# A change to a kernel

A Trainium2 kernel in raw Bass. Each change is traced through the code before it is run; then its result is given, and at the end why.

## The inputs

From the reference program:

~~~python
kernel_name = 'mk_sandwich_d1_jaxref_r8_e0248d'
_drawn_inputs = setup_inputs
def setup_inputs(seed: int=0):
    np.random.seed(seed)
    _w = jnp.asarray
    def _L0_attn_setup():
        import jax, jax.numpy as jnp
        import numpy as np
        B, T, C = (4, 512, 128)
        key = jax.random.key(seed)
        ks = jax.random.split(key, 6)
        s = 1.0 / np.sqrt(C)
        x = jax.random.normal(ks[0], (B, T, C), dtype=jnp.float32)
        Wi = jax.random.uniform(ks[1], (C, C), jnp.float32, -s, s)
        bi = jax.random.uniform(ks[2], (C,), jnp.float32, -s, s)
        Wr = jax.random.uniform(ks[3], (C, C), jnp.float32, -s, s)
        br = jax.random.uniform(ks[4], (C,), jnp.float32, -s, s)
        cap_lambda = jax.random.uniform(ks[5], (1,), jnp.float32, 0.9, 0.999)
        return {'x': x, 'Wi': Wi, 'bi': bi, 'Wr': Wr, 'br': br, 'cap_lambda': cap_lambda}
    _L0_attn_in = _L0_attn_setup()
    def _L0_ffn_setup():
        import jax, jax.numpy as jnp
        import numpy as np
        E = 32
        K = 4
        H = 128
        I = 96
        ROUTED_SCALING_FACTOR = 1.0
        key = jax.random.key(seed)
        k0, k1, k2, k3, k4, k5 = jax.random.split(key, 6)
        return {'hidden_states': jax.random.normal(k0, (1, 256, H), jnp.float32), 'gate_w': jax.random.normal(k1, (E, H), jnp.float32) * 0.02, 'w1': jax.random.normal(k2, (E, H, I), jnp.float32) * 0.02, 'w3': jax.random.normal(k3, (E, H, I), jnp.float32) * 0.02, 'w2': jax.random.normal(k4, (E, I, H), jnp.float32) * 0.02, 'e_bias': jax.random.normal(k5, (E,), jnp.float32) * 0.02}
    _L0_ffn_in = _L0_ffn_setup()
    _d = {'L0_attn_x': _L0_attn_in['x'], 'L0_attn_Wi': _L0_attn_in['Wi'], 'L0_attn_bi': _L0_attn_in['bi'], 'L0_attn_Wr': _L0_attn_in['Wr'], 'L0_attn_br': _L0_attn_in['br'], 'L0_attn_cap_lambda': _L0_attn_in['cap_lambda'], 'L0_ffn_gate_w': _L0_ffn_in['gate_w'], 'L0_ffn_w1': _L0_ffn_in['w1'], 'L0_ffn_w3': _L0_ffn_in['w3'], 'L0_ffn_w2': _L0_ffn_in['w2'], 'L0_ffn_e_bias': _L0_ffn_in['e_bias']}
    _x0 = _d['L0_attn_x']
    _d['L0_attn_x'] = jax.random.normal(jax.random.fold_in(jax.random.key(seed), 1), (16, 256, 128), dtype=_x0.dtype)
    del _x0
    return _d
def setup_inputs(seed=0):
    import zlib
    import numpy as np
    out = dict(_drawn_inputs(seed))
    spreads = {}
    factors = {'L0_attn_br': 4.451}
    for name, (base, spread) in spreads.items():
        noise = np.random.default_rng([zlib.crc32(name.encode()), seed]).standard_normal(out[name].shape)
        drawn = base * np.exp(spread * noise) if base else spread * noise
        out[name] = jnp.asarray(drawn.astype(out[name].dtype))
    for name, factor in factors.items():
        out[name] = (out[name] * factor).astype(out[name].dtype)
    return out
~~~

## The kernel

This version passes the check below. Parts that the changes do not touch are left out, as marked.

~~~python
from contextlib import ExitStack
import concourse.bass as bass
# ... lines 3 to 9 stand in the diff
U32 = mybir.dt.uint32
I32 = mybir.dt.int32
P = 128
EPS = 1e-5
K = 4
GT = 4
HALVES = 2
SLOTS = 4
DVE_TABLES = 26
def sandwich_kernel(nc: bass.Bass, x, Wi, bi, Wr, br, cap, gate_w, w1, w3, w2, e_bias, out, xs, ys):
    B, T, C = x.shape
    E, _, I = w1.shape
    TILES = B * T // P
    G = TILES // GT
    GH = G // HALVES
# ... lines 25 to 28 left out
    MAX_BLOCKS = ys[0].shape[0] // P
# ... lines 30 to 32 left out
    with ExitStack() as ctx:
        def sb(name, shape, dt=F32):
            return ctx.enter_context(nc.sbuf_tensor(name, shape, dt))
        def sem(name):
            return ctx.enter_context(nc.semaphore(name))
        bank = [ctx.enter_context(nc.psum_tensor(f"bank{i}", [P, 512], F32)) for i in range(8)]
        ps_xnT, ps_zi, ps_zr, ps_h, ps_x2T, ps_logit, ps_pos = bank[:7]
        ps_setup = bank[7]
        ps_xbT, ps_gu, ps_aT, ps_y = (bank[2 * i:2 * i + 2] for i in range(4))
        wi_raw, wr_raw, gate_raw = sb("wi_raw", [P, C]), sb("wr_raw", [P, C]), sb("gate_raw", [E, C])
# ... lines 43 to 50 stand in the diff
        ebias = sb("ebias", [P, E])
        ident = sb("ident", [P, P])
        before = sb("before", [P, P], BF16)
        ones = sb("ones", [P, P], BF16)
# ... lines 55 to 88 left out
        xb = sb("xb", [P, SLOTS, C])
        xbT_h, xbT_l = sb("xbT_h", [C, 2, 2, P], F16), sb("xbT_l", [C, 2, 2, P], F16)
        act_t, silu2, act_a = (sb(n, [P, 2, 2, I]) for n in ("act_t", "silu2", "act_a"))
        act_h, act_l = sb("act_h", [P, 2, 2, I], F16), sb("act_l", [P, 2, 2, I], F16)
        aT, yb = sb("aT", [I, 2, 2, 2, P], F16), sb("yb", [P, 2, 2, C])
        yk = [sb(f"yk{h}", [P, TH, K, C]) for h in range(HALVES)]
        w13_raw = yk[1][:].rearrange("p t k c -> p (t k c)")[:, 0:E * 2 * I].rearrange("p (e w i) -> p e w i", e=E, w=2)
# ... lines 96 to 102 stand in the diff
        v_var1, a_std1, v_rstd1, v_shift1, a_xn, pe_xnT, a_xnT, pe_z, a_t, a_at, a_at2, a_gate = (sem(n) for n in (
            "v_var1", "a_std1", "v_rstd1", "v_shift1", "a_xn", "pe_xnT", "a_xnT", "pe_z", "a_t", "a_at", "a_at2", "a_gate"))
        v_gated, v_gx, v_scan, pe_h = (sem(n) for n in ("v_gated", "v_gx", "v_scan", "pe_h"))
        v_sth, v_varh, a_stdh, v_rstdh, v_shifth, a_hn, v_x1, v_st2, v_var2, a_std2, v_st1 = (sem(n) for n in (
            "v_sth", "v_varh", "a_stdh", "v_rstdh", "v_shifth", "a_hn", "v_x1", "v_st2", "v_var2", "a_std2", "v_st1"))
        v_rstd2, v_shift2, a_xn2, pe_x2T, a_x2T, a_x2c, pe_logit, a_th = (sem(n) for n in (
            "v_rstd2", "v_shift2", "a_xn2", "pe_x2T", "a_x2T", "a_x2c", "pe_logit", "a_th"))
        v_biased, v_top, v_top_i, v_top_f, v_hot, v_mask, v_add4, v_seen = (sem(n) for n in (
            "v_biased", "v_top", "v_top_i", "v_top_f", "v_hot", "v_mask", "v_add4", "v_seen"))
        v_chosen, v_wsel, v_wscore, v_wsum, v_winv, v_wt = (sem(n) for n in (
            "v_chosen", "v_wsel", "v_wscore", "v_wsum", "v_winv", "v_wt"))
        pe_pos, v_pos, v_picked, v_rowf, v_row = (sem(n) for n in ("pe_pos", "v_pos", "v_picked", "v_rowf", "v_row"))
        l_act, l_tab, l_mix = (sem(n) for n in ("l_act", "l_tab", "l_mix"))
        s_scat = [sem(f"s_scat{h}") for h in range(HALVES)]
        v_pack = sem("v_pack")
        pe_cnt, v_tcol, pe_tab, v_tab = sem("pe_cnt"), sem("v_tcol"), sem("pe_tab"), sem("v_tab")
        s_fill = [sem(f"s_fill{h}") for h in range(HALVES)]
        s_tail = [sem(f"s_tail{h}") for h in range(HALVES)]
        s_xb = [[sem(f"s_xb{h}_{u}") for u in range(SLOTS)] for h in range(HALVES)]
        s_ys = [[sem(f"s_ys{h}_{p}") for p in range(2)] for h in range(HALVES)]
        b_xT, b_xh, b_xl, b_gu, b_tanh, b_silu, b_act, b_ah, b_al, b_aT, b_aTc, b_y, b_yc = (
            [sem(f"{n}{h}") for h in range(HALVES)] for n in (
                "b_xT", "b_xh", "b_xl", "b_gu", "b_tanh", "b_silu", "b_act", "b_ah", "b_al", "b_aT", "b_aTc", "b_y", "b_yc"))
        v_wmax, pe_wmax, v_wrow, pe_wrow, v_wscale, a_wh, v_wl = (sem(n) for n in (
            "v_wmax", "pe_wmax", "v_wrow", "pe_wrow", "v_wscale", "a_wh", "v_wl"))
        s_yk = [sem(f"s_yk{g}") for g in range(G)]
        c_ve, c_std, c_rstd, s_fin, c_fin = (sem(n) for n in ("c_ve", "c_std", "c_rstd", "s_fin", "c_fin"))
        s_out = sem("s_out")
# ... lines 131 to 138 left out
        def steps_value(eng, h):
            eng.wait_ge(v_tab, h + 1)
            return eng.value_load(steps_of[h][0:1, 0:1], min_val=TH * K // SLOTS - 3, max_val=MAX_BLOCKS // SLOTS - 3)
        def rows_loader(eng, name, n):
            regs = [eng.alloc_register(f"{name}{i}") for i in range(n)]
            def load(table, at, top):
                eng.load(regs, table[0:1, bass.ds(at, n)])
# ... lines 146 to 149 left out
        def zero_tails(eng, load_four, h):
            eng.wait_ge(v_tab, h + 1)
            with eng.Fori(0, E // 4) as e:
                for r in load_four(tail_of[h], e * 4, E * REGION - P):
                    eng.dma_start(xs[h][bass.ds(r, P), :], zeros[:]).then_inc(s_tail[h], 16)
        block = ctx.enter_context(nc.Block())
        @block.sync
        def _(sp):
            sp.dma_start(x_sb[:, 0:GT, :], x_rows[:, 0:GT, :]).then_inc(s_x, 16)
            sp.dma_start(wi_raw[:], Wi).then_inc(s_wmix, 16)
            sp.dma_start(wr_raw[:], Wr).then_inc(s_wmix, 16)
            sp.dma_start(gate_raw[:], gate_w).then_inc(s_wmix, 16)
            with nc.allow_non_contiguous_dma(reason="one bias per channel"):
                sp.dma_start(bias_i[:], bi.rearrange("(p a) -> p a", a=1)).then_inc(s_small, 16)
                sp.dma_start(bias_r[:], br.rearrange("(p a) -> p a", a=1)).then_inc(s_small, 16)
                sp.dma_start(decay[:, 0:1], cap.rearrange("(a b) -> a b", a=1).to_broadcast([P, 1])).then_inc(s_small, 16)
                sp.dma_start(ebias[:], e_bias.rearrange("(a b) -> a b", a=1).to_broadcast([P, E])).then_inc(s_small, 16)
            for g in range(1, G):
                sp.wait_ge(s_x, 16 * g)
                sp.dma_start(x_sb[:, g * GT:(g + 1) * GT, :], x_rows[:, g * GT:(g + 1) * GT, :]).then_inc(s_x, 16)
            sp.wait_ge(s_const, 2)
            for h in range(HALVES):
                sp.dma_start(xs[h][E * REGION:E * REGION + SLOTS * P, :].rearrange("(n p) c -> p n c", p=P),
                             zeros[:].unsqueeze(1).to_broadcast([P, SLOTS, C])).then_inc(s_fill[h], 16)
                sp.dma_start(ys[h].rearrange("(n p) c -> p n c", p=P)[:, TH * K:, :],
                             zeros[:].unsqueeze(1).to_broadcast([P, MAX_BLOCKS - TH * K, C])).then_inc(s_fill[h], 16)
            four = rows_loader(sp, "row", SLOTS)
            def blocks(h, most_before):
                sp.wait_ge(s_fill[h], 32)
                sp.wait_ge(s_tail[h], 16 * E)
                sp.wait_ge(s_scat[h], 16 * TH * K)
                most = steps_value(sp, h)
# ... lines 182 to 211 stand in the diff
            for h in range(HALVES):
                most_before = blocks(h, most_before)
            for h in range(HALVES):
                for g in range(h * GH, h * GH + GH):
                    sp.wait_ge(c_fin, g + 1)
                    sp.dma_start(out_rows[:, g * GT:(g + 1) * GT, :], x_sb[:, g * GT:(g + 1) * GT, :]).then_inc(s_out, 16)
            sp.wait_ge(s_out, 16 * G)
        @block.gpsimd
        def _(pool):
            pool.memset(zeros[:], 0.0).then_inc(s_const, 1)
            pool.memset(ident[:], 0.0).then_inc(s_z0, 1)
# ... lines 223 to 228 left out
            pool.memset(wmax[:], 0.0)
# ... lines 230 to 233 left out
            pool.affine_select(out=ident[:], in_=ident[:], compare_op=ALU.not_equal, fill=1.0, base=0,
# ... lines 235 to 237 left out
            for h in range(HALVES):
                for g in range(h * GH, h * GH + GH):
                    pool.wait_ge(v_row, g + 1)
                    pool.wait_ge(a_x2c, g + 1)
                    for j in range(GT):
                        for k in range(K):
                            pool.indirect_dma_start(
                                out=xs[h], out_offset=bass.IndirectOffsetOnAxis(
                                    ap=row_xs[:, (g * GT + j) * K + k:(g * GT + j) * K + k + 1], axis=0),
                                in_=xn2_all[:, g * GT + j, :],
                                in_offset=None).then_inc(s_scat[h], 16)
                if h:
                    zero_tails(pool, rows_loader(pool, "tail", 4), h)
            for h in range(HALVES):
# ... lines 252 to 258 stand in the diff
                        for k in range(K):
                            pool.indirect_dma_start(
                                out=yk[h][:, g * GT + j - h * TH, k, :], out_offset=None, in_=ys[h],
                                in_offset=bass.IndirectOffsetOnAxis(ap=row_ys[:, (g * GT + j) * K + k:(g * GT + j) * K + k + 1], axis=0),
                            ).then_inc(s_yk[g], 16)
        @block.scalar
# ... lines 265 to 273 stand in the diff
            act.wait_ge(l_act, 2)
            act.activation(decay[:, 3:4], decay[:, 2:3], ACT.Ln, bias=1.0).then_inc(s_decay, 1)
            act.mul(bias_i[:], bias_i[:], 0.5)
            act.mul(bias_r[:], bias_r[:], 0.5).then_inc(s_bias, 1)
# ... lines 278 to 280 left out
            def norm(out, source, rstd, shift):
                for j in range(GT):
                    ins = act.activation(out[:, j, :], source(j), ACT.Identity, bias=shift[:, j:j + 1], scale=rstd[:, j:j + 1])
                return ins
            def norm_first(g):
                act.wait_ge(v_shift1, g + 1)
                ge(act, pe_xnT, g)
                norm(xn, lambda j: x_sb[:, bass.ds(g * GT + j, 1), :].rearrange("p a c -> p (a c)"),
                     rstd1, shift1).then_inc(a_xn, 1)
            def copy_first(g):
# ... lines 291 to 293 left out
                act.copy(xnT[:], ps_xnT[:]).then_inc(a_xnT, 1)
            def gates(g):
                act.wait_ge(pe_z, g + 1)
                act.activation(ti[:], ps_zi[:], ACT.Tanh, bias=bias_i[:], scale=0.5)
                act.activation(tr[:], ps_zr[:], ACT.Tanh, bias=bias_r[:], scale=0.5).then_inc(a_t, 1)
                act.wait_ge(a_t, g + 1)
                ge(act, v_scan, g)
                act.activation(at[:], tr[:], ACT.Exp, bias=decay[:, 5:6], scale=decay[:, 5:6]).then_inc(a_at, 1)
# ... lines 302 to 306 left out
            def root(g):
                act.wait_ge(a_at2, g + 1)
                act.activation(bq[:], at2[:], ACT.Sqrt, bias=decay[:, 4:5], scale=-0.25).then_inc(a_gate, 1)
# ... lines 310 to 318 left out
            def norm_second(g):
# ... lines 320 to 322 left out
                norm(xn2, lambda j: x_sb[:, bass.ds(g * GT + j, 1), :].rearrange("p a c -> p (a c)"),
                     rstd2, shift2).then_inc(a_xn2, 1)
            def copy_second(g):
                act.wait_ge(pe_x2T, g + 1)
                ge(act, pe_logit, g)
                act.copy(xn2T[:], ps_x2T[:]).then_inc(a_x2T, 1)
            def keep_second(g):
                act.wait_ge(a_xn2, g + 1)
                act.copy(xn2_all[:, bass.ds(g * GT, GT), :], xn2[:]).then_inc(a_x2c, 1)
            def scores(g):
                act.wait_ge(pe_logit, g + 1)
                ge(act, v_chosen, g)
                act.activation(th[:].rearrange("p j e -> p (j e)"), ps_logit[:, 0:GT * E], ACT.Tanh,
                               scale=0.5).then_inc(a_th, 1)
            def step(s, mix, nxt, old, sec, rt):
                if rt:
                    scores(s - 3)
                if mix:
                    gates(s)
                if nxt:
                    std_first(s + 1)
                if mix:
                    root(s)
                if old:
                    std_mixed(s - 1)
                if sec:
                    std_second(s - 2)
                    norm_second(s - 2)
                if old:
                    norm_mixed(s - 1)
                if nxt:
                    norm_first(s + 1)
                if sec:
                    copy_second(s - 2)
                if nxt:
                    copy_first(s + 1)
                if sec:
                    keep_second(s - 2)
            std_first(0)
            norm_first(0)
# ... lines 363 to 375 stand in the diff
                    wait_apart(act, b_y[h - 1], most_before * 2 + 6)
                most_before = most
# ... lines 378 to 383 stand in the diff
                            act.wait_ge(b_y[h], t - 5)
                        act.copy(aT[:, p, :, :, :].rearrange("i b f t -> i (b f t)"),
                                 ps_aT[p][0:I, :].bitcast(F16)[:, 0:4 * P]).then_inc(b_aTc[h], 1)
# ... lines 387 to 395 stand in the diff
                            "t (b w i) -> t b w i", b=2, w=2)[:, :, 0, :], ACT.Tanh, scale=wscale[:, 2:3]).then_inc(b_tanh[h], 1)
                for t in range(6):
                    slot(t, t % 2, stages(t))
# ... lines 399 to 405 stand in the diff
                act.activation(std3[:, g % 2, :], mv3[:, g % 2, :, 1], ACT.Sqrt, bias=eps_c[:]).then_inc(c_std, 1)
        @block.vector
        def _(dve):
            def bn(source, st):
# ... lines 410 to 416 left out
            def x_tile(g):
                return lambda j: x_sb[:, bass.ds(g * GT + j, 1), :].rearrange("p a c -> p (a c)")
            def stats_first(g):
                wait_apart(dve, s_x, 16 * (g + 1))
# ... lines 421 to 428 left out
            def shift(g, v_rstd, r, mv, out, v_shift):
                dve.wait_ge(v_rstd, g + 1)
                dve.scalar_tensor_tensor(out=out[:], in0=mv[:, :, 0], scalar=-1.0, in1=r[:],
                                         op0=ALU.mult, op1=ALU.mult).then_inc(v_shift, 1)
            def recur(g):
                dve.wait_ge(a_gate, g + 1)
                dve.scalar_tensor_tensor(out=gated[:], in0=ti[:], scalar=1.0, in1=xnT[:],
                                         op0=ALU.add, op1=ALU.mult).then_inc(v_gated, 1)
                dve.wait_ge(v_gated, g + 1)
                dve.tensor_tensor(gx[:], bq[:], gated[:], ALU.mult).then_inc(v_gx, 1)
            def scan(g):
                dve.wait_ge(v_gx, g + 1)
                ge(dve, pe_h, g)
                for t in range(0, GC, SEQ):
                    ins = dve.tensor_tensor_scan(hT[:, t:t + SEQ], at[:, t:t + SEQ], gx[:, t:t + SEQ], 0.0,
                                                 ALU.mult, ALU.add)
                ins.then_inc(v_scan, 1)
            def add_mixed(g):
                dve.wait_ge(a_hn, g + 1)
                dve.tensor_tensor(x_sb[:, bass.ds(g * GT, GT), :], x_sb[:, bass.ds(g * GT, GT), :], hn[:],
                                  ALU.add).then_inc(v_x1, 1)
            def choose(g):
                dve.wait_ge(a_th, g + 1)
                dve.scalar_tensor_tensor(out=biased[:], in0=th[:], scalar=0.5,
                                         in1=ebias_half[:].unsqueeze(1).to_broadcast([P, GT, E]),
                                         op0=ALU.mult, op1=ALU.add).then_inc(v_biased, 1)
# ... lines 455 to 464 left out
            def one_hot(g):
                dve.wait_ge(v_top_f, g + 1)
                dve.tensor_tensor(hot_all[:, bass.ds(g * GT, GT), :, :],
                                  iota_e[:].unsqueeze(1).unsqueeze(1).to_broadcast([P, GT, K, E]),
                                  top_f[:].unsqueeze(3).to_broadcast([P, GT, K, E]), ALU.is_equal).then_inc(v_hot, 1)
            def masks(g):
                wait_apart(dve, v_hot, g + 1)
                ge(dve, pe_pos, g)
                with nc.allow_low_precision(reason="a mask of zeros and ones"):
                    dve.tensor_reduce(mask[:], hot_all[:, bass.ds(g * GT, GT), :, :].rearrange("p j k e -> p j e k"),
                                      AX_X, ALU.add).then_inc(v_mask, 1)
            def weights_chosen(g):
                dve.tensor_tensor(chosen[:], hot_all[:, bass.ds(g * GT, GT), :, :],
                                  th[:].unsqueeze(2).to_broadcast([P, GT, K, E]), ALU.mult).then_inc(v_chosen, 1)
            def count(g, reset=0):
                dve.wait_ge(v_mask, g + 1)
                dve.tensor_reduce(add4[:], mask[:].rearrange("p j e -> p e j"), AX_X, ALU.add).then_inc(v_add4, 1)
                dve.wait_ge(v_chosen, g + 1)
                dve.tensor_reduce(wsel[:], chosen[:], AX_X, ALU.add).then_inc(v_wsel, 1)
# ... lines 484 to 487 left out
                with nc.allow_low_precision(reason="counts of at most 16"):
                    dve.tensor_tensor(seen[:], seen[:], add4[:], ALU.add).then_inc(v_seen, 1)
            def rows(g):
                dve.wait_ge(v_pos, g + 1)
                dve.tensor_tensor(picked[:], hot_all[:, bass.ds(g * GT, GT), :, :],
                                  pos[:].unsqueeze(2).to_broadcast([P, GT, K, E]), ALU.mult).then_inc(v_picked, 1)
                dve.wait_ge(v_wsel, g + 1)
                dve.tensor_scalar(wscore[:], wsel[:], 0.5, 0.5, ALU.mult, ALU.add).then_inc(v_wscore, 1)
                wait_apart(dve, v_picked, g + 1)
                group = row_f[:, bass.ds(g * GT, GT), :]
                dve.tensor_reduce(group, picked[:], AX_X, ALU.add).then_inc(v_rowf, 1)
                dve.wait_ge(v_wscore, g + 1)
                dve.tensor_reduce(wsum[:], wscore[:], AX_X, ALU.add).then_inc(v_wsum, 1)
                dve.wait_ge(v_rowf, g + 1)
                dve.tensor_copy(row_xs[:, bass.ds(g * GT * K, GT * K)].rearrange("p (j k) -> p j k", j=GT),
# ... lines 503 to 509 stand in the diff
                if nxt:
                    stats_first(s + 1)
                if old:
                    wait_apart(dve, v_sth, s)
                    aggregate(sth, mvh).then_inc(v_varh, 1)
                if rt:
                    choose(s - 3)
                if nxt:
                    var_first(s + 1)
                if rt:
# ... lines 520 to 522 left out
                    dve.tensor_copy(top_f[:], top_i[:, :, 0:K]).then_inc(v_top_f, 1)
                if rt:
                    one_hot(s - 3)
                    masks(s - 3)
# ... lines 527 to 532 stand in the diff
                    dve.wait_ge(v_winv, s - 2)
                    dve.tensor_tensor(wt_all[:, bass.ds((s - 3) * GT, GT), :], wscore[:],
                                      winv[:].unsqueeze(2).to_broadcast([P, GT, K]), ALU.mult).then_inc(v_wt, 1)
                if old:
                    rstd(s - 1, a_stdh, rstdh, stdh, v_rstdh)
                if sec:
                    shift(s - 2, v_rstd2, rstd2, mv2, shift2, v_shift2)
                if nxt:
                    rstd(s + 1, a_std1, rstd1, std1, v_rstd1)
                if old:
                    shift(s - 1, v_rstdh, rstdh, mvh, shifth, v_shifth)
                if nxt:
                    shift(s + 1, v_rstd1, rstd1, mv1, shift1, v_shift1)
                if mix:
                    recur(s)
                if mix:
                    scan(s)
                if old:
# ... lines 551 to 555 left out
            def tables(h):
                n = [h * DVE_TABLES + 1]
                def link(ins):
                    n[0] += 1
                    ins.then_inc(l_tab, 1)
                    dve.wait_ge(l_tab, n[0])
                dve.wait_ge(pe_cnt, h + 1)
                link(dve.tensor_copy(cnt[:], ps_pos[:, 128:128 + E]))
# ... lines 564 to 566 left out
                link(dve.tensor_scalar(cnt_up[:], cnt[:], float(P - 1), None, ALU.add))
                link(dve.tensor_scalar(nblk_i[:], cnt_up[:], 7, None, ALU.logical_shift_right))
                link(dve.tensor_copy(nblk[:], nblk_i[:]))
                link(dve.tensor_tensor_scan(cum[:], ones_e[:], nblk[:], 0.0, ALU.mult, ALU.add))
                link(dve.tensor_scalar(past[:], cum[:], iota_p[:], None, ALU.is_le))
                link(dve.tensor_tensor(past_n[:], past[:], nblk[:], ALU.mult))
                link(dve.tensor_reduce(tcol[:, 0:1], past[:], AX_X, ALU.add))
                link(dve.tensor_reduce(tcol[:, 1:2], past_n[:], AX_X, ALU.add))
                link(dve.tensor_scalar(tcol[:, 2:3], tcol[:, 0:1], float(E - 1), None, ALU.min))
                link(dve.tensor_tensor(tcol[:, 3:4], iota_p[:], tcol[:, 1:2], ALU.subtract))
                link(dve.tensor_scalar(tcol[:, 4:5], tcol[:, 3:4], float(P), None, ALU.mult))
                link(dve.scalar_tensor_tensor(out=tcol[:, 5:6], in0=tcol[:, 0:1], scalar=float(REGION), in1=tcol[:, 4:5],
                                              op0=ALU.mult, op1=ALU.add))
                dve.tensor_tensor(past_n[:], cnt[:], region_e[:], ALU.add).then_inc(v_tcol, 1)
                link(dve.tensor_scalar(steps_u[:, 0:1], cum[0:1, E - 1:E], -1.0 - 2.0 * SLOTS, None, ALU.add))
                link(dve.tensor_scalar(steps_of[h][:], steps_u[:, 0:1], SLOTS.bit_length() - 1, None, ALU.logical_shift_right))
# ... lines 583 to 585 left out
                link(dve.tensor_copy(expert_of[h][:], ps_setup[0:1, 0:P]))
                dve.tensor_copy(row_of[h][:], ps_setup[0:1, P:2 * P]).then_inc(v_tab, 1)
                link(dve.tensor_tensor(past[:], cum[:], nblk[:], ALU.subtract))
                link(dve.scalar_tensor_tensor(out=pack[:], in0=past[:], scalar=float(P), in1=region_e[:],
                                              op0=ALU.mult, op1=ALU.subtract))
                for g in range(h * GH, (h + 1) * GH):
                    link(dve.tensor_tensor(picked[:], hot_all[:, g * GT:(g + 1) * GT, :, :],
                                           pack[:].unsqueeze(1).unsqueeze(1).to_broadcast([P, GT, K, E]), ALU.mult))
                    link(dve.tensor_reduce(wsel[:], picked[:], AX_X, ALU.add))
# ... lines 595 to 604 stand in the diff
                def link(ins):
                    n[0] += 1
# ... lines 607 to 630 stand in the diff
            dve.memset(decay[:, 4:5], 0.25)
            dve.wait_ge(s_decay, 1)
            dve.scalar_tensor_tensor(out=decay[:, 5:6], in0=decay[:, 0:1], scalar=0.0, in1=decay[:, 3:4],
                                     op0=ALU.max, op1=ALU.add).then_inc(l_tab, 1)
            dve.wait_ge(l_tab, 1)
            dve.tensor_scalar(decay[:, 5:6], decay[:, 5:6], -4.0, None, ALU.mult).then_inc(s_decay, 1)
            dve.wait_ge(s_setT, 1)
            dve.tensor_copy(wiT[:], ps_setup[:, 0:P])
            dve.tensor_copy(wrT[:], ps_setup[:, P:2 * P])
            dve.tensor_copy(gateT[:], ps_setup[:, 2 * P:2 * P + E]).then_inc(s_wT, 1)
            dve.wait_ge(s_const, 2)
            dve.tensor_copy(ident_h[:], ident[:]).then_inc(s_wT, 1)
            dve.tensor_scalar(ebias_half[:], ebias[:], 0.5, None, ALU.add).then_inc(v_ebias, 1)
            dve.wait_ge(v_ebias, 1)
# ... lines 645 to 661 stand in the diff
                    for p in range(2):
                        wait_apart(dve, s_ys[0][p], most_before * 16 + 48)
                most_before = most
                def slot(t, q, p, on):
                    gu = ps_gu[p][:, 0:4 * I].rearrange("t (b w i) -> t b w i", b=2, w=2)
                    if on[2]:
# ... lines 668 to 689 stand in the diff
                    for p in range(2):
                        slot(q * 2 + 4 + p, q, p, stages())
                for t in range(4):
                    slot(most * 2 + 6 + t, most + 1 + t // 2, t % 2, stages(left=t))
            def combine(g, h):
                b = g % 2
                n = [g * (K + 1)]
                def link(ins):
                    n[0] += 1
                    ins.then_inc(l_mix, 1)
                    wait_apart(dve, l_mix, n[0])
# ... lines 701 to 703 left out
                for k in range(K):
                    for j in range(GT):
                        t = g * GT + j
                        y = yk[h][:, t - h * TH, k, :]
                        if k == 0:
                            ins = dve.tensor_scalar(mix[:, b, j, :], y, wt_all[:, t, 0:1], None, ALU.mult)
                        else:
                            ins = dve.scalar_tensor_tensor(out=mix[:, b, j, :], in0=y, scalar=wt_all[:, t, k:k + 1],
                                                           in1=mix[:, b, j, :], op0=ALU.mult, op1=ALU.add)
                    link(ins)
                link(bn(lambda j: mix[:, b, j, :], st3))
                aggregate(st3, mv3[:, b, :, :]).then_inc(c_ve, 1)
                assert n[0] == (g + 1) * (K + 1)
            def finish(g):
# ... lines 718 to 721 left out
                for j in range(GT):
                    dve.tensor_scalar(mix[:, b, j, :], mix[:, b, j, :], mv3[:, b, j, 0:1], rstd3[:, b, j:j + 1],
                                      ALU.subtract, ALU.mult).then_inc(s_fin, 1)
                dve.wait_ge(s_fin, GT * (g + 1))
                dve.tensor_tensor(x_sb[:, g * GT:(g + 1) * GT, :], mix[:, b, :, :], x_sb[:, g * GT:(g + 1) * GT, :],
                                  ALU.add).then_inc(c_fin, 1)
            dve.tensor_scalar(wt_all[:], wt_all[:], wscale[:, 3:4], None, ALU.mult).then_inc(v_wt, 1)
            dve.wait_ge(v_wt, G + 1)
            for g in range(G):
# ... lines 731 to 733 left out
            finish(G - 1)
        @block.tensor
        def _(pe):
            pe.wait_ge(s_const, 2)
            pe.wait_ge(s_wmix, 48)
            pe.transpose(ps_setup[:, 0:P], wi_raw[:], ident[:])
            pe.transpose(ps_setup[:, P:2 * P], wr_raw[:], ident[:])
            pe.transpose(ps_setup[:, 2 * P:2 * P + E], gate_raw[:], ident[0:E, 0:E]).then_inc(s_setT, 1)
            def turn_first(g):
                pe.wait_ge(a_xn, g + 1)
                ge(pe, a_xnT, g)
                for j in range(GT):
                    ins = pe.transpose(ps_xnT[:, j * P:(j + 1) * P], xn[:, j, :], ident[:])
# ... lines 747 to 751 left out
            def mixed(g):
                pe.wait_ge(v_scan, g + 1)
                ge(pe, a_hn, g)
                for j in range(GT):
                    ins = pe.transpose(ps_h[:, j * P:(j + 1) * P], hT[:, j * P:(j + 1) * P], ident[:])
                ins.then_inc(pe_h, 1)
            def turn_second(g):
                pe.wait_ge(a_xn2, g + 1)
                ge(pe, a_x2T, g)
                for j in range(GT):
                    ins = pe.transpose(ps_x2T[:, j * P:(j + 1) * P], xn2[:, j, :], ident[:])
# ... lines 763 to 780 left out
            def tables(h):
# ... lines 782 to 784 left out
                pe.transpose(ps_setup[0:1, 0:P], tcol[:, 2:3], ident[:])
                pe.transpose(ps_setup[0:1, P:2 * P], tcol[:, 5:6], ident[:]).then_inc(pe_tab, 1)
            def step(s, mix, nxt, sec, rt, reset=0):
                if rt:
                    positions(s - 3, reset)
                if sec:
                    turn_second(s - 2)
                if nxt:
                    turn_first(s + 1)
                if mix:
                    mixed(s)
                if sec:
                    router(s - 2)
                if nxt:
                    mixer(s + 1)
            turn_first(0)
            pe.wait_ge(s_wT, 2)
            mixer(0)
# ... lines 803 to 812 stand in the diff
            tables(0)
# ... lines 814 to 820 stand in the diff
                if h:
                    wait_apart(pe, b_yc[h - 1], most_before * 2 + 6)
                most_before = most
                def slot(t, q, p, on, e_gu, e_y):
                    o = 1 - p
                    if on[0]:
                        for b in range(2):
                            pe.wait_ge(s_xb[h][2 * p + b], q * 16 + 48)
                            ins = pe.transpose(ps_xbT[p][:, b * P:(b + 1) * P], xb[:, 2 * p + b, :], ident[:])
                        ins.then_inc(b_xT[h], 1)
                    if on[1]:
                        pe.wait_ge(b_xl[h], t)
                        if on[3]:
                            pe.wait_ge(b_act[h], t - 2)
                        for b in range(2):
                            dst = ps_gu[o][:, b * 2 * I:(b + 1) * 2 * I]
                            w_h, w_l = (w[:, bass.ds(e_gu[b], 1), :, :].rearrange("c a w i -> c (a w i)")
                                        for w in (w13_h, w13_l))
# ... lines 839 to 842 left out
                    if on[4]:
                        pe.wait_ge(b_aTc[h], t - 3)
                        if on[6]:
                            pe.wait_ge(b_yc[h], t - 5)
                        for b in range(2):
                            dst = ps_y[p][:, b * P:(b + 1) * P]
                            w_h, w_l = (w[:, bass.ds(e_y[b], 1), :].rearrange("i a c -> i (a c)") for w in (w2_h, w2_l))
# ... lines 850 to 853 left out
                    if on[3]:
                        pe.wait_ge(b_al[h], t - 2)
                        aT16 = ps_aT[o][0:I, :].bitcast(F16)
                        for b in range(2):
                            for f, part in enumerate((act_h, act_l)):
                                at16 = (2 * b + f) * P
                                ins = pe.transpose(aT16[:, at16:at16 + P], part[:, o, b, :], ident_h[:])
                        ins.then_inc(b_aT[h], 1)
                def step(t, q, on0, on1):
                    e_y = back_experts(expert_of[h], q * SLOTS, E - 1) if on1[4] else [None] * 4
                    at = 0 if isinstance(q, int) and q == -2 else q * SLOTS + 6
                    e_gu = gu_experts(expert_of[h], at, E - 1)
                    if isinstance(q, int) and q == -2:
                        e_gu = [None] * 2 + e_gu[0:2]
                    slot(t, q, 0, on0, e_gu[0:2], e_y[0:2])
                    slot(t + 1, q, 1, on1, e_gu[2:4], e_y[2:4])
                for t in (0, 2, 4):
                    step(t, t // 2 - 2, stages(t), stages(t + 1))
                with pe.Fori(1, most + 1) as q:
                    step(q * 2 + 4, q, stages(), stages())
                for t in (0, 2):
                    step(most * 2 + 6 + t, most + 1 + t // 2, stages(left=t), stages(left=t + 1))
_INS = ["L0_attn_x", "L0_attn_Wi", "L0_attn_bi", "L0_attn_Wr", "L0_attn_br", "L0_attn_cap_lambda",
        "L0_ffn_gate_w", "L0_ffn_w1", "L0_ffn_w3", "L0_ffn_w2", "L0_ffn_e_bias"]
def kernel(**inputs):
# ... lines 879 to 884 left out
    for name in _INS:
        a = _np.ascontiguousarray(inputs[name])
        arrays[f"in_{name}_dram"] = a
        args.append(nc.dram_tensor(f"in_{name}_dram", a.shape, _mybir.dt.from_np(a.dtype), kind="ExternalInput").ap())
    shape = inputs["L0_attn_x"].shape
    experts = inputs["L0_ffn_gate_w"].shape[0]
    fp32 = _mybir.dt.float32
    args.append(nc.dram_tensor("out_0_dram", shape, fp32, kind="ExternalOutput").ap())
    tokens = shape[0] * shape[1] // HALVES
    blocks = -(-(tokens * K // P + experts - 1) // SLOTS) * SLOTS
    for kind, rows in (("xs", (experts + 1) * (tokens + P)), ("ys", blocks * P)):
# ... lines 896 to 899 left out
~~~

## The check

Each version is built for the chip and then run in the instruction-level simulator with its race detector on. The run must end, and the outputs must be finite and agree with the reference within bounds. A version can fail by a data race, a semaphore race, a deadlock, NaN or inf, wrong values, a read of memory that it has not written, or a refusal by the build. The simulator fills memory that was never written with NaN and refuses most reads of bytes that still belong to an earlier tile.

## Change 1, to the kernel above

~~~diff
--- before.py
+++ after.py
@@ -3,7 +3,7 @@
 from concourse import mybir
 ALU = mybir.AluOpType
 ACT = mybir.ActivationFunctionType
-AX_X = mybir.AxisListType.X
+AX_X, AX_XY = mybir.AxisListType.X, mybir.AxisListType.XY
 F32 = mybir.dt.float32
 BF16 = mybir.dt.bfloat16
 F16 = mybir.dt.float16
@@ -43,8 +43,8 @@
         wiT, wrT, gateT = sb("wiT", [C, P]), sb("wrT", [C, P]), sb("gateT", [C, E])
         w13_h, w13_l = sb("w13_h", [C, E, 2, I], F16), sb("w13_l", [C, E, 2, I], F16)
         w2_h, w2_l = sb("w2_h", [I, E, C], F16), sb("w2_l", [I, E, C], F16)
-        wmax, wtop = sb("wmax", [P, 2]), sb("wtop", [1, 2])
-        wpow, wrow, wscale = sb("wpow", [1, 2]), sb("wrow", [1, 8]), sb("wscale", [P, 8])
+        wmax, wtop3 = sb("wmax", [P, 3]), sb("wtop3", [1, 3])
+        wtop, wpow, wrow, wscale = sb("wtop", [1, 2]), sb("wpow", [1, 2]), sb("wrow", [1, 8]), sb("wscale", [P, 8])
         ones_row = sb("ones_row", [1, P])
         ident_h = sb("ident_h", [P, P], F16)
         bias_i, bias_r, decay = sb("bias_i", [P, 1]), sb("bias_r", [P, 1]), sb("decay", [P, 6])
@@ -96,7 +96,8 @@
         w2_raw = yk[0][:].rearrange("p t k c -> p (t k c)")[0:I, 0:E * C].rearrange("p (e c) -> p e c", e=E)
         mix = sb("mix", [P, 2, GT, C])
         st3, mv3, std3, rstd3 = sb("st3", [P, GT, 6]), sb("mv3", [P, 2, GT, 2]), sb("std3", [P, 2, GT]), sb("rstd3", [P, 2, GT])
-        s_wmix, s_wexp, s_small, s_x = sem("s_wmix"), sem("s_wexp"), sem("s_small"), sem("s_x")
+        s_wmix, s_small, s_x = sem("s_wmix"), sem("s_small"), sem("s_x")
+        s_wexp = [sem(f"s_wexp{i}") for i in (1, 3, 2)]
         v_ebias = sem("v_ebias")
         s_const, s_z0, s_setT, s_wT, s_bias, s_decay = (sem(n) for n in (
             "s_const", "s_z0", "s_setT", "s_wT", "s_bias", "s_decay"))
@@ -182,30 +183,19 @@
                 top = (E + 1) * REGION - P
                 def load(r, u):
                     sp.dma_start(xb[:, u, :], xs[h][bass.ds(r, P), :]).then_inc(s_xb[h][u], 16)
-                def store(q, p):
-                    sp.wait_ge(b_yc[h], q * 2 + p + 1)
-                    sp.dma_start(ys[h][bass.ds((q * SLOTS + 2 * p) * P, 2 * P), :].rearrange("(b p) c -> p b c", p=P),
-                                 yb[:, p, :, :]).then_inc(s_ys[h][p], 16)
-                def step(q, stored):
+                def step(q):
                     rows = four(row_of[h], q * SLOTS + SLOTS, top)
                     for p in range(2):
                         sp.wait_ge(b_xT[h], q * 2 + p + 1)
                         for u in (2 * p, 2 * p + 1):
                             load(rows[u], u)
-                        if stored is not None:
-                            store(stored, p)
                 rows = four(row_of[h], 0, top)
                 if h:
                     wait_apart(sp, b_xT[h - 1], most_before * 2 + 6)
                 for u in range(SLOTS):
                     load(rows[u], u)
-                step(0, None)
-                step(1, None)
-                with sp.Fori(0, most) as q:
-                    step(q + 2, q)
-                for q in range(3):
-                    for p in range(2):
-                        store(most + q, p)
+                with sp.Fori(0, most + 2) as q:
+                    step(q)
                 return most
             zero_tails(sp, four, 0)
             most_before = None
@@ -252,7 +242,7 @@
                 steps = steps_value(pool, h)
                 for p in range(2):
                     wait_apart(pool, s_ys[h][p], steps * 16 + 48)
-                pool.wait_ge(v_wl, 1)
+                pool.wait_ge(v_wl, 4)
                 pool.wait_ge(v_pack, (h + 1) * GH)
                 for g in range(h * GH, h * GH + GH):
                     for j in range(GT):
@@ -265,9 +255,9 @@
         def _(act):
             act.wait_ge(s_small, 64)
             act.wait_ge(s_wmix, 48)
-            act.dma_start(w13_raw[:, :, 0, :], w1.rearrange("e h i -> h e i")).then_inc(s_wexp, 16)
-            act.dma_start(w13_raw[:, :, 1, :], w3.rearrange("e h i -> h e i")).then_inc(s_wexp, 16)
-            act.dma_start(w2_raw, w2.rearrange("e i h -> i e h")).then_inc(s_wexp, 16)
+            act.dma_start(w13_raw[:, :, 0, :], w1.rearrange("e h i -> h e i")).then_inc(s_wexp[0], 16)
+            act.dma_start(w13_raw[:, :, 1, :], w3.rearrange("e h i -> h e i")).then_inc(s_wexp[1], 16)
+            act.dma_start(w2_raw, w2.rearrange("e i h -> i e h")).then_inc(s_wexp[2], 16)
             act.activation(decay[:, 1:2], decay[:, 0:1], ACT.Abs).then_inc(l_act, 1)
             act.wait_ge(l_act, 1)
             act.activation(decay[:, 2:3], decay[:, 1:2], ACT.Exp, scale=-1.0).then_inc(l_act, 1)
@@ -363,13 +353,14 @@
             copy_first(0)
             for s in range(4):
                 step(s, True, True, s >= 1, s >= 2, s >= 3)
-            act.wait_ge(v_wscale, 1)
-            act.activation(w13_h[:], w13_raw, ACT.Identity, scale=wscale[:, 0:1]).then_inc(a_wh, 1)
-            act.activation(w2_h[:], w2_raw, ACT.Identity, scale=wscale[0:I, 1:2]).then_inc(a_wh, 1)
             with act.Fori(4, G - 1) as s:
                 step(s, True, True, True, True, True)
+            act.wait_ge(v_wscale, 1)
             for s in range(G - 1, G + 3):
                 step(s, s < G, False, s <= G, s <= G + 1, True)
+                e = slice((s - G + 1) * E // 4, (s - G + 2) * E // 4)
+                act.activation(w13_h[:, e, :, :], w13_raw[:, e, :, :], ACT.Identity, scale=wscale[:, 0:1])
+                act.activation(w2_h[:, e, :], w2_raw[:, e, :], ACT.Identity, scale=wscale[0:I, 1:2]).then_inc(a_wh, 1)
             for h in range(HALVES):
                 most = steps_value(act, h)
                 if h:
@@ -378,6 +369,10 @@
                 act.preload_act_table(ACT.Tanh)
                 def slot(t, p, on):
                     o = 1 - p
+                    if on[5]:
+                        act.wait_ge(b_yc[h], t - 4)
+                        act.dma_start(ys[h][bass.ds((t - 5) * (2 * P), 2 * P), :].rearrange("(b p) c -> p b c", p=P),
+                                      yb[:, o, :, :]).then_inc(s_ys[h][o], 16)
                     if on[4]:
                         act.wait_ge(b_aT[h], t - 3)
                         if on[6]:
@@ -387,9 +382,6 @@
                     if on[0]:
                         act.wait_ge(b_xT[h], t + 1)
                         act.copy(xbT_h[:, p, :, :].rearrange("c b t -> c (b t)"), ps_xbT[p][:, 0:2 * P]).then_inc(b_xh[h], 1)
-                    if on[2]:
-                        act.wait_ge(b_act[h], t - 1)
-                        act.copy(act_h[:, p, :, :], act_a[:, p, :, :]).then_inc(b_ah[h], 1)
                     if on[1]:
                         act.wait_ge(b_gu[h], t)
                         act.activation(act_t[:, o, :, :], ps_gu[o][:, 0:4 * I].rearrange(
@@ -399,7 +391,7 @@
                 with act.Fori(1, most + 1) as q:
                     for p in range(2):
                         slot(q * 2 + 4 + p, p, stages())
-                for t in range(4):
+                for t in range(5):
                     slot(most * 2 + 6 + t, t % 2, stages(left=t))
             for g in range(G):
                 act.wait_ge(c_ve, g + 1)
@@ -503,7 +495,7 @@
                                 group).then_inc(v_row, 1)
                 dve.wait_ge(v_wsum, g + 1)
                 dve.reciprocal(winv[:], wsum[:]).then_inc(v_winv, 1)
-            def step(s, mix, nxt, old, sec, rt):
+            def step(s, mix, nxt, old, sec, rt, between=None):
                 if old:
                     wait_apart(dve, pe_h, s)
                     bn(lambda j: ps_h[:, j * P:(j + 1) * P], sth).then_inc(v_sth, 1)
@@ -527,6 +519,8 @@
                     weights_chosen(s - 3)
                     count(s - 3)
                     rows(s - 3)
+                if between:
+                    between()
                 if sec:
                     rstd(s - 2, a_std2, rstd2, std2, v_rstd2)
                 if rt:
@@ -595,10 +589,10 @@
                     dve.tensor_tensor(row_ys[:, g * GT * K:(g + 1) * GT * K].rearrange("p (j k) -> p j k", j=GT),
                                       row_f[:, g * GT:(g + 1) * GT, :], wsel[:], ALU.add).then_inc(v_pack, 1)
                 assert n[0] == (h + 1) * DVE_TABLES + 1
-            def weights_max():
-                dve.wait_ge(s_wexp, 48)
-                dve.tensor_reduce(wmax[:, 0:1], w13_raw.rearrange("c e w i -> c (e w i)"), AX_X, ALU.max, apply_absolute_value=True)
-                dve.tensor_reduce(wmax[0:I, 1:2], w2_raw.rearrange("i e c -> i (e c)"), AX_X, ALU.max,
+            def weights_max(part):
+                dve.wait_ge(s_wexp[part], 16)
+                raw = w13_raw[:, :, part, :] if part < 2 else w2_raw
+                dve.tensor_reduce(wmax[0:raw.shape[0], part:part + 1], raw, AX_XY, ALU.max,
                                   apply_absolute_value=True).then_inc(v_wmax, 1)
             def weights_scale():
                 n = [0]
@@ -607,24 +601,22 @@
                     ins.then_inc(v_wrow, 1)
                     dve.wait_ge(v_wrow, n[0])
                 dve.wait_ge(pe_wmax, 1)
-                link(dve.tensor_reduce(wtop[:], ps_setup[0:1, 0:2 * P].rearrange("a (w p) -> a w p", w=2), AX_X, ALU.max))
-                link(dve.tensor_scalar(wtop[:], wtop[:], 2.0 ** -60, None, ALU.max))
+                link(dve.tensor_reduce(wtop3[:], ps_setup[0:1, 0:3 * P].rearrange("a (w p) -> a w p", w=3), AX_X, ALU.max))
+                link(dve.tensor_scalar(wtop[:], wtop3[:, 1:3], 2.0 ** -60, None, ALU.max))
+                link(dve.tensor_tensor(wtop[:, 0:1], wtop[:, 0:1], wtop3[:, 0:1], ALU.max))
                 link(dve.tensor_scalar(wpow[:].bitcast(U32), wtop[:].bitcast(U32), 0x7F800000, None, ALU.bitwise_and))
                 link(dve.tensor_scalar(wrow[:, 4:6], wpow[:], 2.0, None, ALU.mult))
                 link(dve.reciprocal(wrow[:, 0:2], wrow[:, 4:6]))
                 link(dve.tensor_copy(wrow[:, 2:3], wpow[:, 0:1]))
                 link(dve.tensor_tensor(wrow[:, 6:7], wrow[:, 4:5], wrow[:, 4:5], ALU.mult))
                 link(dve.tensor_tensor(wrow[:, 3:4], wrow[:, 6:7], wpow[:, 1:2], ALU.mult))
-                dve.wait_ge(pe_wrow, 1)
-                dve.tensor_copy(wscale[:, 0:4], ps_setup[:, 0:4]).then_inc(v_wscale, 1)
-            def weights_rest():
-                dve.wait_ge(v_wscale, 1)
-                for part, (lo, hi, raw) in enumerate(((w13_l[:], w13_h[:], w13_raw), (w2_l[:], w2_h[:], w2_raw))):
-                    dve.wait_ge(a_wh, part + 1)
-                    rows = raw.shape[0]
-                    ins = dve.scalar_tensor_tensor(out=lo, in0=raw, scalar=wscale[0:rows, part:part + 1], in1=hi,
-                                                   op0=ALU.mult, op1=ALU.subtract)
-                ins.then_inc(v_wl, 1)
+            def weights_rest(quarter):
+                dve.wait_ge(a_wh, quarter + 1)
+                e = slice(quarter * E // 4, (quarter + 1) * E // 4)
+                dve.scalar_tensor_tensor(out=w13_l[:, e, :, :], in0=w13_raw[:, e, :, :], scalar=wscale[:, 0:1],
+                                         in1=w13_h[:, e, :, :], op0=ALU.mult, op1=ALU.subtract)
+                dve.scalar_tensor_tensor(out=w2_l[:, e, :], in0=w2_raw[:, e, :], scalar=wscale[0:I, 1:2],
+                                         in1=w2_h[:, e, :], op0=ALU.mult, op1=ALU.subtract).then_inc(v_wl, 1)
             stats_first(0)
             var_first(0)
             dve.wait_ge(s_small, 64)
@@ -645,17 +637,18 @@
             rstd(0, a_std1, rstd1, std1, v_rstd1)
             shift(0, v_rstd1, rstd1, mv1, shift1, v_shift1)
             for s in range(4):
-                step(s, True, True, s >= 1, s >= 2, s >= 3)
-                if s == 2:
-                    weights_max()
-            weights_scale()
+                step(s, True, True, s >= 1, s >= 2, s >= 3,
+                     between=[None, lambda: weights_max(0), lambda: (weights_max(1), weights_max(2)), weights_scale][s])
+            dve.wait_ge(pe_wrow, 1)
+            dve.tensor_copy(wscale[:, 0:4], ps_setup[:, 0:4]).then_inc(v_wscale, 1)
             with dve.Fori(4, GH + 3) as s:
                 step(s, True, True, True, True, True)
-            weights_rest()
             tables(0)
             for s in range(GH + 3, G + 3):
-                step(s, s < G, s + 1 < G, s <= G, s <= G + 1, True)
+                step(s, s < G, s + 1 < G, s <= G, s <= G + 1, True,
+                     between=(lambda: weights_rest(s - G)) if s >= G else None)
             tables(1)
+            weights_rest(3)
             for h in range(HALVES):
                 most = steps_value(dve, h)
                 if h:
@@ -668,22 +661,27 @@
                         dve.wait_ge(b_tanh[h], t - 1)
                         dve.scalar_tensor_tensor(out=silu2[:, p, :, :], in0=act_t[:, p, :, :], scalar=1.0,
                                                  in1=gu[:, :, 0, :], op0=ALU.add, op1=ALU.mult).then_inc(b_silu[h], 1)
-                        dve.wait_ge(b_silu[h], t - 1)
-                        if on[4]:
-                            dve.wait_ge(b_al[h], t - 3)
-                        dve.tensor_tensor(act_a[:, p, :, :], silu2[:, p, :, :], gu[:, :, 1, :], ALU.mult).then_inc(b_act[h], 1)
                     if on[0]:
                         dve.wait_ge(b_xh[h], t + 1)
                         dve.tensor_tensor(xbT_l[:, p, :, :].rearrange("c b t -> c (b t)"), ps_xbT[p][:, 0:2 * P],
                                           xbT_h[:, p, :, :].rearrange("c b t -> c (b t)"), ALU.subtract).then_inc(b_xl[h], 1)
                     if on[2]:
-                        dve.wait_ge(b_ah[h], t - 1)
-                        dve.tensor_tensor(act_l[:, p, :, :], act_a[:, p, :, :], act_h[:, p, :, :], ALU.subtract).then_inc(b_al[h], 1)
+                        dve.wait_ge(b_silu[h], t - 1)
+                        if on[4]:
+                            dve.wait_ge(b_al[h], t - 3)
+                        dve.tensor_tensor(act_a[:, p, :, :], silu2[:, p, :, :], gu[:, :, 1, :], ALU.mult).then_inc(b_act[h], 1)
                     if on[4]:
                         dve.wait_ge(b_y[h], t - 3)
                         if on[6]:
                             dve.wait_ge(s_ys[h][p], q * 16)
                         dve.tensor_copy(yb[:, p, :, :].rearrange("t b c -> t (b c)"), ps_y[p][:, 0:2 * P]).then_inc(b_yc[h], 1)
+                    if on[2]:
+                        dve.wait_ge(b_act[h], t - 1)
+                        if on[4]:
+                            dve.wait_ge(b_aT[h], t - 3)
+                        dve.tensor_copy(act_h[:, p, :, :], act_a[:, p, :, :]).then_inc(b_ah[h], 1)
+                        dve.wait_ge(b_ah[h], t - 1)
+                        dve.tensor_tensor(act_l[:, p, :, :], act_a[:, p, :, :], act_h[:, p, :, :], ALU.subtract).then_inc(b_al[h], 1)
                 for t in range(6):
                     slot(t, t // 2 - 2, t % 2, stages(t))
                 with dve.Fori(1, most + 1) as q:
@@ -803,10 +801,11 @@
             for s in range(4):
                 step(s, True, True, s >= 2, s >= 3)
                 if s == 2:
-                    pe.wait_ge(v_wmax, 1)
-                    pe.transpose(ps_setup[0:1, 0:P], wmax[:, 0:1], ident[:])
-                    pe.transpose(ps_setup[0:1, P:2 * P], wmax[:, 1:2], ident[:]).then_inc(pe_wmax, 1)
-            pe.wait_ge(v_wrow, 8)
+                    pe.wait_ge(v_wmax, 3)
+                    for part in range(3):
+                        ins = pe.transpose(ps_setup[0:1, part * P:(part + 1) * P], wmax[:, part:part + 1], ident[:])
+                    ins.then_inc(pe_wmax, 1)
+            pe.wait_ge(v_wrow, 9)
             pe.matmul(ps_setup[:, 0:4], ones_row[:], wrow[:, 0:4], start=True, stop=True).then_inc(pe_wrow, 1)
             with pe.Fori(4, GH + 3) as s:
                 step(s, True, True, True, True)
@@ -814,7 +813,7 @@
             for s in range(GH + 3, G + 3):
                 step(s, s < G, s + 1 < G, s < G + 2, True, 1)
             tables(1)
-            pe.wait_ge(v_wl, 1)
+            pe.wait_ge(v_wl, 4)
             back_experts, gu_experts = rows_loader(pe, "expert_y", 4), rows_loader(pe, "expert_gu", 4)
             for h in range(HALVES):
                 most = steps_value(pe, h)
~~~

### Trace

1. Hunks in order.
- `AX_XY` is added.
- `wmax` grows to [P, 3], `wtop3` [1, 3] is new, and `wtop` stays [1, 2].
- `s_wexp` becomes three semaphores.
- SP loses `store`. Its step loop becomes `sp.Fori(0, most + 2)`.
- Pool waits `v_wl` 4.
- ACT's weight DMAs count on `s_wexp[0..2]`.
- ACT's scaling of `w13_h`/`w2_h` moves to four quarters in its tail steps.
- ACT gains the store `yb` -> `ys`, loses the copy into `act_h`, and runs five closing slots.
- DVE gains `between`, a three-part `weights_max`, a nine-link `weights_scale` and a quartered `weights_rest`. Its slot body is reordered and now holds the `act_h` copy.
- PE transposes three columns, waits `v_wrow` 9, then `v_wl` 4.

2. SP loads. Before, steps ran 0, 1, then q+2 for q < most, so 0..most+1. `Fori(0, most + 2)` gives the same range. With the first four loads, each slot u gets most+3 loads, and PE waits `q * 16 + 48` for q = -2..most, which is 16..16(most+3). The highest table read is (most+1)*4+4..+7. With MAX_BLOCKS = 96 (64+31 rounded up) and most at most 21, that is entry 95 of 128. The counts agree.

3. Does ACT store the right item from the right buffer? Slot t waits `b_yc[h], t - 4` and stores item t-5 from `yb[:, o]`. The parity of t-5 is 1-p = o. At t=5: item 0, wait 1. At q=1, p=0: t=6, item 1, rows 256..511. The last is left=4: t=2most+10, item 2most+5, the last of 2most+6. Its end row is (2most+6)*256; at most=21 that is 12288 = 96*128, exactly the size of `ys`. The definition of `stages` is left out. `on[6]` is read, so index 5 exists, and the printed drain (stage k active while left < k) makes left=4 run stage 5 only.

4. Is `yb` overwritten under a store? DVE in slot t=2q+4+p writes item t-4 after `s_ys[h][p] >= q*16`. Item t-6 = 2(q-1)+p is store number q of its parity, so the count is exact. Two stores of one parity are never in flight together, because the later one needs a `b_yc` that follows this wait. The warning of the Trainium skill's DMA page about two DMAs sharing a semaphore is therefore met.

5. Who orders the store after the zero fill of `ys`? ACT waits no `s_fill`. The chain is: SP waits `s_fill[h], 32` before the loads, PE waits `s_xb`, and everything up to `b_yc` follows from that. The fill has landed. Pool still waits `steps * 16 + 48` per parity, and most+3 stores per parity reach it. DVE's start of half 1 has the same total.

6. Can the moved store close a cycle? ACT slot t needs `b_yc` t-4, from DVE slot t-1. That slot needs `b_xh` t (ACT slot t-1), `b_tanh` t-2 (ACT slot t-2), `b_y` t-4 (PE slot t-1, which needs `b_aTc` t-4 from ACT slot t-1), and the store of item t-7, issued in ACT slot t-2. All of these are earlier ACT slots, so there is no cycle.

7. DVE's new order in slot t: silu, `xbT_l`, `act_a`, `yb`, `act_h`, `act_l`. `b_xh` t+1 needs ACT slot t up to `on[0]`, hence PE slot t `on[0]` and PE slot t-1. The latter needs `b_al` t-3 from DVE slot t-2. `b_y` t-3 needs PE slot t through `on[4]`, hence `b_xl` t and `b_act` t-2, both from DVE slot t-1, and `b_aTc` t-3 from ACT slot t. ACT gets that far on `b_yc` t-4 and `b_aT` t-3. No wait points at the later half of the same DVE slot.

8. `act_h` reuse: PE read item t-4 from `act_h[:, p]` in slot t-1 and counted `b_aT` to t-3. DVE waits exactly that under `on[4]` before both the `act_h` and `act_l` writes. The reads of `act_a` after its write are behind `b_act` t-1 and `b_ah` t-1, so the skill's warning that the DRAIN does not protect a same-engine read is met. `act_a` is rewritten after `b_al` t-3.

9. ACT lost its wait on `b_act`. Does anything still protect `act_t[:, o]`? Item t-1 replaces item t-3. ACT waits `b_gu` t, and PE issued it after `b_act` t-2, which follows the silu read of item t-3. The same wait protects bank `ps_gu[o]`. DVE's later product reads `ps_gu[p]`, while ACT's tanh reads `ps_gu[o]`: different banks. PE rewrites `ps_gu[p]` in slot t+1, only after `b_act` t-1.

10. Weight maxima. Part 0 reads w1 after `s_wexp[0]` 16, part 1 reads w3, part 2 reads w2 on 96 partitions. Rows 96..127 of column 2 come from `pool.memset(wmax[:], 0.0)`. DVE waited `s_const` 2 before its steps; the exact place of the second increment is left out. The XY reduce of [P, 32, 96] to [P, 1] names both free axes. Parts 1 and 2 run inside DVE step 2, and PE waits `v_wmax` 3 after its own step 2.

11. `weights_scale` runs inside DVE step 3 and waits `pe_wmax`. PE reaches it after step 2, which needs `v_scan` 3 and ACT step 2, all fed by DVE step 2. No stall. Columns 0:384 of `ps_setup` fit the 512, and the old `gateT` data was copied out before `s_wT`. Links: reduce, max, max, and, mult, reciprocal, copy, square, product = 9, matching PE's wait 9. `wtop` = (max(w3, w1), w2), as the scales expect. The `pe_wrow` wait sits after DVE step 3, and PE needs only `v_scan` 4 and similar for it.

12. Quarters. ACT steps G-1..G+2 (7..10) cover experts 0..7, 8..15, 16..23, 24..31, with `a_wh` reaching 4. DVE steps 8, 9, 10 take quarters 0..2, waiting `a_wh` 1..3 from ACT steps 7, 8, 9, which need DVE steps no later than 7, 8, 9. The lambda is called within its own iteration, so s is current. Quarter 3 follows `tables(1)` and waits 4. DVE's dropped `v_wscale` wait is replaced: ACT waited it before `a_wh`. ScalarE is strict FIFO, so the increment on `w2_h` also follows the `w13_h` quarter.

13. Raw weights live in `yk`. Pool's gathers wait `v_wl` 4, after the last DVE read and, through `a_wh` 4, the last ACT read. PE waits `v_wl` 4 after `tables(1)`, and DVE needs nothing of the back half before giving it.

14. Weighing: no fault found. The riskiest new access is DVE's write of `act_h`, closed by `dve.wait_ge(b_aT[h], t - 3)`. Next is the ACT store, closed by `act.wait_ge(b_yc[h], t - 4)` and DVE's `s_ys` wait. What remains is the unseen `stages` at left=4 and the builder's shape rule for the XY reduce. The forecast is a pass.

Verdict before the run: it passes the check (chance of passing: 89 in 100).

### Result

The version passed the check.

## Why change 1 passed

A near version deadlocked:

~~~text
DeadlockException: Deadlock detected!
simulate(): machine quiescent with 15 timeline(s) still parked — deadlock:
  Core 0: DVE waits for PE, PE waits for ACT, ACT waits for DVE.
  The program has branches, so an instruction said to be still to come may never run.
  Core 0: DVE is stuck at I-2202 (TensorCopy, kernel.py:614): pe_wrow (Sem222) is 0 and must be >= 1. PE I-3666 (Matmult, kernel.py:809) would add 1, but comes 22 instructions af
~~~

From that version to this one:

~~~diff
--- before.py
+++ after.py
@@ -611,6 +611,4 @@
                 link(dve.tensor_tensor(wrow[:, 6:7], wrow[:, 4:5], wrow[:, 4:5], ALU.mult))
                 link(dve.tensor_tensor(wrow[:, 3:4], wrow[:, 6:7], wpow[:, 1:2], ALU.mult))
-                dve.wait_ge(pe_wrow, 1)
-                dve.tensor_copy(wscale[:, 0:4], ps_setup[:, 0:4]).then_inc(v_wscale, 1)
             def weights_rest(quarter):
                 dve.wait_ge(a_wh, quarter + 1)
@@ -642,4 +640,6 @@
                 step(s, True, True, s >= 1, s >= 2, s >= 3,
                      between=[None, lambda: weights_max(0), lambda: (weights_max(1), weights_max(2)), weights_scale][s])
+            dve.wait_ge(pe_wrow, 1)
+            dve.tensor_copy(wscale[:, 0:4], ps_setup[:, 0:4]).then_inc(v_wscale, 1)
             with dve.Fori(4, GH + 3) as s:
                 step(s, True, True, True, True, True)
~~~

The easiest place to break was the wait on `pe_wrow`. `weights_scale` now runs as `between` inside DVE's step 3, ahead of that step's `rstd`, `shift`, `recur` and `scan`. PE raises `pe_wrow` only after its whole loop `for s in range(4)`, so after its own step 3, whose `mixed` has `pe.wait_ge(v_scan, g + 1)`, that is 4. DVE gives the fourth `v_scan` later in the same step 3.

In this version `dve.wait_ge(pe_wrow, 1)` stands after DVE's loop, so step 3 finishes, PE passes, waits `v_wrow` 9 and issues the matmul. The wait on `pe_wmax` can stay inside, because PE gives it after its step 2.

The near version kept the `pe_wrow` wait and the `wscale` copy inside `weights_scale`. Its message shows DVE stuck at the `TensorCopy` with `pe_wrow` 0, the PE `Matmult` still to come, and the ring DVE, PE, ACT. PE waits for ACT within step 3 and ACT waits for DVE's results there; the exact pair is likely `a_xn` or `a_xn2` against a shift count, as the message is cut. The rule comes from code and message: each engine runs its stream in order, so a wait may not precede the work its increment depends on.

The trace in hindsight. The forecast was right. Step 11 decided it: the `pe_wrow` wait "sits after DVE step 3", while PE needs `v_scan` 4 first. It did not spell out the ring that an earlier place would close.

Step 2's entry holds on recount: the highest is (21+1)*4+7 = 95. Step 3 speaks of "the printed drain (stage k active while left < k)", but that rule is not printed: `stages` is left out, so the rule is an inference.

Steps 3 to 8 rest on the left-out `stages`; step 10 on a left-out increment of `s_const`. The pass settles in the simulator both `stages(left=4)` and the XY reduce. The chip is not run.

To carry over. When a block with a cross-engine wait moves into the middle of a pipelined step, check that the awaited increment does not come after another engine's work that needs the rest of that same step.
